# A change to a kernel

A Trainium2 kernel in raw Bass. Each change is traced through the code before it is run; then its result is given, and at the end why.

## The inputs

From the reference program:

~~~python
kernel_name = 'mk_conv_attn_hybrid_d4_conv_nchw512_r4_acbb0f'
~~~

The reference program's inputs, by name, type and shape:

~~~text
x: float32 [16, 128, 16, 16]
L0_conv_conv_w: float32 [32, 128, 1, 1]
L0_conv_conv_b: float32 [32]
L0_conv_conv_k_w: float32 [1, 2, 1, 1]
L0_conv_conv_k_b: float32 [1]
L0_conv_conv_k2_w: float32 [1, 2, 1, 1]
L0_conv_conv_k2_b: float32 [1]
L0_conv_conv_kernel_w: float32 [25, 1, 1, 1]
L0_conv_conv_kernel_b: float32 [25]
L0_conv_conv_kernel2_w: float32 [9, 1, 1, 1]
L0_conv_conv_kernel2_b: float32 [9]
L0_conv_adap_bias: float32 [32]
L0_conv_atrous_bias: float32 [32]
L0_conv_fuse_w: float32 [128, 64, 1, 1]
L0_conv_fuse_b: float32 [128]
L2_attn_Wq: float32 [128, 128]
L2_attn_bq: float32 [128]
L2_attn_Wk: float32 [128, 128]
L2_attn_bk: float32 [128]
L2_attn_Wv: float32 [128, 128]
L2_attn_bv: float32 [128]
L2_attn_Wo: float32 [128, 128]
L2_attn_bo: float32 [128]
L2_ffn_router_w: float32 [8, 128]
L2_ffn_w_gate: float32 [8, 128, 256]
L2_ffn_w_up: float32 [8, 128, 256]
L2_ffn_w_down: float32 [8, 256, 128]
L3_attn_Wq: float32 [128, 128]
L3_attn_Wkv: float32 [256, 128]
L3_ffn_Wg: float32 [128, 8]
L3_ffn_W: float32 [8, 128, 512]
L3_ffn_V: float32 [8, 128, 512]
L3_ffn_W2: float32 [8, 512, 128]
~~~

## The kernel

This version passes the check below. Parts that the changes do not touch are left out, as marked.

~~~python
from contextlib import ExitStack
import concourse.bass as bass
from concourse import mybir
F32 = mybir.dt.float32
F32R = mybir.dt.float32r
U32 = mybir.dt.uint32
I32 = mybir.dt.int32
ALU = mybir.AluOpType
ACT = mybir.ActivationFunctionType
AX_X = mybir.AxisListType.X
P = 128
N, C, H, W = 16, 128, 16, 16
PIX = H * W
TOK = N * PIX
# ... lines 15 to 45 left out
class Step:
    def __init__(self, i, c, width):
        self.i, self.c, self.width = i, c, width
    def __add__(self, d):
        return Step(self.i, self.c + d, self.width)
    @property
    def n(self):
        return self.width * self.i + self.c
    @property
    def round(self):
        return self.i + self.c // self.width
    @property
    def b(self):
        return self.c % 2
    @property
    def b4(self):
        return self.c % 4
    @property
    def reuses(self):
        return not (isinstance(self.i, int) and self.c < self.width)
def pipeline(eng, stages, items, width=4):
    lags = [lag for lag, _ in stages]
    start, end = max(lags) + width, items - 1 + min(lags)
    rounds = (end - start) // width
    def step(at, known=None):
        for lag, body in stages:
            item = None if known is None else known - lag
            if item is None or 0 <= item < items:
                body(at + -lag, item == 0, item == items - 1)
    for s in range(min(lags), start):
        step(Step(0, s, width), s)
    with eng.Fori(0, rounds) as i:
        for c in range(width):
# ... lines 79 to 84 stand in the diff
    Kit.used.clear()
    with nc.Block() as block:
        @block.gpsimd
        def _(pool):
            nc.gpsimd.sem_clear(range(numbers[0], numbers[-1] + 1))
def channel_means(nc, step, stats, out):
    step(nc.vector.tensor_tensor(out, stats[:, :, 1], stats[:, :, 4], ALU.add))
    return nc.vector.tensor_scalar(out, out, 0.5, None, ALU.mult)
def variances(nc, step, stats, tmp, out, count):
    step(nc.vector.tensor_tensor(tmp, stats[:, :, 1], stats[:, :, 4], ALU.subtract))
    step(nc.vector.scalar_tensor_tensor(tmp, tmp, 0.25, tmp, ALU.mult, ALU.mult))
    step(nc.vector.tensor_tensor(out, stats[:, :, 2], stats[:, :, 5], ALU.add))
    return nc.vector.scalar_tensor_tensor(out, out, 1.0 / count, tmp, ALU.mult, ALU.add)
def adaptive_conv(nc, top, x_dram, cw_dram, cb_dram, f1_dram, f2_dram, fuse_dram, ab_dram, fb_dram,
                  taps_dram, scal_dram):
    X, ps = top.X, top.ps
    with ExitStack() as ctx:
        k = Kit(nc, ctx)
        xn = top.T[:].rearrange("p t c -> p (t c)")
        cw = k.sb("cw", [P, P])
        cb = k.sb("cb", [P, 1])
        f1 = k.sb("f1", [P, P])
        f2 = k.sb("f2", [P, P])
        fuse = k.sb("fuse", [2 * CM, P])
        ab = k.sb("ab", [2 * CM, 1])
        fb = k.sb("fb", [P, 1])
        taps = k.sb("taps", [P, 4, TAP_TILES])
        scal = k.sb("scal", [P, 6])
        gavg = top.gavg
        stats = k.sb("stats", [P, N, 6])
# ... lines 115 to 145 left out
        def _(sp):
            for i in range(4):
                sp.dma_start(X[:, i * (TOK // 4):(i + 1) * (TOK // 4)],
                             x_dram[:, i * (TOK // 4):(i + 1) * (TOK // 4)]).then_inc(x_in[i], 16)
            for dst, src in ((cw, cw_dram), (cb, cb_dram), (f1, f1_dram), (f2, f2_dram), (fuse, fuse_dram),
                             (ab, ab_dram), (fb, fb_dram)):
                sp.dma_start(dst[:], src).then_inc(w_in, 16)
            sp.dma_start(taps[:], taps_dram).then_inc(taps_in, 16)
            sp.dma_start(scal[:], scal_dram.partition_broadcast(P)).then_inc(taps_in, 16)
# ... lines 155 to 170 left out
        def _(act):
# ... lines 172 to 175 left out
            def normed(pair):
# ... lines 177 to 181 left out
            def features(pair, b):
# ... lines 183 to 190 left out
            def lone_taps(pair):
                for a in range(2):
                    n = 2 * pair + a
                    act.wait_ge(wimg_used, n + 1)
                    for t in LONE:
                        last = nc.scalar.activation(wimg[:, a, t, :], f1[:], ACT.Copy,
                                                    scale=gk[:, 0, bass.ds(n, 1), t])
                    last.then_inc(lone_ready, 1)
            for pair in range(2):
                normed(pair)
# ... lines 201 to 203 left out
            with act.Fori(0, N // 4 - 1) as i:
                for b in range(2):
                    features(2 * i + b, b)
                    normed(2 * i + b + 2)
                    lone_taps(2 * i + b)
            for b in range(2):
                features(N // 2 - 2 + b, b)
                lone_taps(N // 2 - 2 + b)
        @block.tensor
        def _(pe):
# ... lines 214 to 223 left out
            def features(pair, b):
# ... lines 225 to 238 left out
            for b in range(2):
                features(b, b)
            keep_warm(nc, top, 3, 7, xn)
            with pe.Fori(0, N // 4 - 1) as i:
                for b in range(2):
# ... lines 244 to 247 left out
                    features(pair + 2, b)
# ... lines 249 to 254 left out
        def _(dve):
# ... lines 256 to 277 left out
            step(nc.vector.tensor_tensor(dev[:], mean_c[:], top.mean[:], ALU.subtract))
# ... lines 279 to 282 left out
            step(nc.vector.tensor_tensor(pooled[:], mean_c[:], top.mean[:], ALU.subtract))
# ... lines 284 to 341 left out
def box_conv(nc, top, load_next):
    X, T, ps = top.X, top.T, top.ps
    PH, PW = H + 2, W + 2
    with ExitStack() as ctx:
# ... lines 346 to 363 left out
        def _(sp):
            load_next(sp)
        @block.scalar
        def _(act):
# ... lines 368 to 371 left out
            def normed(at, first, last):
# ... lines 373 to 377 left out
            def tokens(at, first, last):
                act.wait_ge(tok_ps, at.n + 5)
                nc.scalar.activation(T[:, bass.ds(2 * at.n, 2), :].rearrange("p t c -> p (t c)"),
                                     ps[:, at.b4, 0:2 * P], ACT.Copy).then_inc(tok_ready, 1)
            pipeline(act, [(-2, normed), (1, tokens)], N)
        @block.gpsimd
        def _(pool):
# ... lines 385 to 390 left out
            pipeline(pool, [(0, middle)], N)
        @block.tensor
        def _(pe):
# ... lines 394 to 409 left out
            pipeline(pe, [(0, transpose)], N)
        @block.vector
        def _(dve):
# ... lines 413 to 419 left out
            step(nc.vector.tensor_tensor(dev[:], mean_c[:], top.mean[:], ALU.subtract))
# ... lines 421 to 434 left out
            def statistics(at, first, last):
                dve.wait_ge(tok_ready, at.n + 5)
                token_statistics(nc, top, at.n)
            pipeline(dve, [(0, row_sums), (3, statistics)], N)
def keep_warm(nc, top, products, bank, rhs=None):
    rhs = top.T[:].rearrange("p t c -> p (t c)") if rhs is None else rhs
    for _ in range(products):
# ... lines 442 to 447 left out
        step = Chain(dve, chain)
# ... lines 449 to 460 left out
def image_loop(eng, body):
    body(0, 0, True, False)
    with eng.Fori(0, (N - 2) // 2) as i:
        for b in (1, 2):
            body(2 * i + b, b % 2, False, False)
    body(N - 1, (N - 1) % 2, False, True)
class AttentionWeights:
    def __init__(self, k):
# ... lines 469 to 476 left out
        self.loaded = k.sem("attention_weights_in")
    def load(self, sp, wq, wk, wv, wo, bq, bk, bv, bo):
        for dst, src in ((self.wq, wq), (self.wk, wk)):
            sp.dma_start(dst[:].rearrange("p g c -> p (g c)"), src).then_inc(self.loaded, 16)
        for dst, src in ((self.wv, wv), (self.wo, wo), (self.bq, bq), (self.bk, bk), (self.bv, bv)):
            sp.dma_start(dst[:], src).then_inc(self.loaded, 16)
        for t in range(2):
            sp.dma_start(self.bo[:, t, :], bo.partition_broadcast(P)).then_inc(self.loaded, 16)
def softmax_attention(nc, top, weights):
# ... lines 486 to 490 left out
    with ExitStack() as ctx:
# ... lines 492 to 494 left out
        w_in = weights.loaded
# ... lines 496 to 538 left out
        def periods(eng, body):
            for n in range(2):
                body(n, n % 2, n)
            with eng.Fori(0, (N - 6) // 2) as i:
                for c in (2, 3):
                    body(2 * i + c, c % 2, None)
            for n in range(N - 4, N):
                body(n, n % 2, n)
# ... lines 547 to 551 left out
        def _(pool):
# ... lines 553 to 557 left out
            def splits(m, b, fresh=False):
# ... lines 559 to 565 left out
                nc.gpsimd.tensor_tensor(qa[:, b], q32[:, b], q_low[:], ALU.subtract).then_inc(qa_ready, 1)
# ... lines 567 to 571 left out
                nc.gpsimd.tensor_tensor(kl[:], k32[:, b], ka[:, b], ALU.subtract).then_inc(kl_ready, 1)
# ... lines 573 to 578 left out
            def normed(m, b):
                wait_apart(pool, xT_ps, m - 1, passed_pool)
                of_tile = lambda v: v[:, bass.ds(2 * m, 2)].unsqueeze(2).broadcast_to([P, 2, C])
                nc.gpsimd.tensor_tensor(xn[:, b], T[:, bass.ds(2 * m, 2), :], of_tile(top.ln_mean),
                                        ALU.subtract).then_inc(centred, 1)
# ... lines 584 to 587 left out
            normed(2, 0)
            def period(n, b, known):
                if image_exists(known, 3):
                    normed(n + 3, 1 - b)
# ... lines 592 to 595 left out
        def _(act):
# ... lines 597 to 601 left out
            def transposed(m, b):
                act.wait_ge(xT_ps, m + 1)
                nc.scalar.activation(xT[:, b, :], XT, ACT.Copy).then_inc(xT_ready, 1)
# ... lines 605 to 614 left out
            def values(m, b, first=False):
# ... lines 616 to 618 left out
                nc.scalar.activation(vaug[:, b, :, :, 1:1 + HD],
                                     V.rearrange("p (t h d) -> p t h d", t=2, d=HD), ACT.Copy).then_inc(v_ready, 1)
# ... lines 621 to 626 left out
            def unnormed(n):
                act.wait_ge(pv_ps, 2 * n + 2)
                nc.scalar.activation(heads_T[:], PV, ACT.Copy).then_inc(headsT_ready, 1)
# ... lines 630 to 822 left out
        def _(dve):
# ... lines 824 to 834 left out
            def normed(m, b):
                for t in range(2):
                    last = nc.vector.tensor_scalar(
                        xn[:, b, t, :], T[:, 2 * m + t, :],
                        top.ln_mean[:, 2 * m + t:2 * m + t + 1], top.ln_rstd[:, 2 * m + t:2 * m + t + 1],
                        ALU.subtract, ALU.mult)
# ... lines 841 to 851 left out
            def normalise(n):
# ... lines 853 to 859 left out
            def add_output(n):
                dve.wait_ge(out_ps, n + 1)
                dve.wait_ge(bo_added, n + 1)
                t = T[:, bass.ds(2 * n, 2), :].rearrange("p t c -> p (t c)")
                nc.vector.tensor_tensor(t, OUT, t, ALU.add).then_inc(tok_ready, 1)
            def statistics(n):
                dve.wait_ge(tok_ready, n + 1)
                token_statistics(nc, top, n)
            normed(0, 0)
            normed(1, 1)
# ... lines 870 to 874 left out
            def period(n, b, known):
# ... lines 876 to 881 left out
                if known != 0:
                    normalise(n - 1)
# ... lines 884 to 889 left out
                if known != 0:
                    add_output(n - 1)
                if image_exists(known, 1):
                    queries_low(n + 1, 1 - b, 0)
                if known != 0:
                    statistics(n - 1)
            periods(dve, period)
            normalise(N - 1)
            add_output(N - 1)
            statistics(N - 1)
def token_statistics(nc, top, n):
    for a in range(2):
        t = 2 * n + a
        last = nc.vector.bn_stats(top.ln_stats[:, bass.ds(t, 1), :].rearrange("p a s -> p (a s)"),
                                  top.T[:, bass.ds(t, 1), :].rearrange("p a c -> p (a c)"))
    return last
class Moe:
    E, TOP = 8, 2
    SLOT_TILES = (TOP * TOK + E * (P - 1)) // P
    def __init__(self, nc, k, hidden, tag):
        self.F = hidden
        self.tag = tag
        self.split = 2 * hidden > 512
        if self.split:
            self.w_high, self.w_low = (k.sb(f"{tag}_{s}", [P, self.E, 2 * hidden], F32R) for s in ("w_high", "w_low"))
        else:
            self.w_in = k.sb(f"{tag}_w_in", [P, self.E, 2 * hidden])
        self.w_out = k.sb(f"{tag}_w_out", [P, self.E, hidden // P, C])
        self.gather = k.sb(f"{tag}_gather", [P, self.SLOT_TILES], U32)
        self.scatter = k.sb(f"{tag}_scatter", [P, self.SLOT_TILES], U32)
        self.expert = k.sb(f"{tag}_expert", [P, self.SLOT_TILES], I32)
        self.weight = k.sb(f"{tag}_weight", [P, self.TOP, TILES])
        self.weights_in = k.sem(f"{tag}_weights_in")
        self.xn_dram = nc.dram_tensor(f"{tag}_normed", [TOK, C], F32, kind="Internal").ap()
        self.by_slot = not self.split
        if self.by_slot:
            self.slots = k.sb(f"{tag}_slots", [P, self.TOP, TILES], U32)
# ... lines 927 to 932 stand in the diff
        self.raw = k.sb("raw_weights", [P, 2, moe.F])
        self.loaded = [k.sem(f"raw_in{b}") for b in range(2)]
        self.high_ready, self.low_ready = k.sem("w_high_rd"), k.sem("w_low_rd")
    def piece(self, w, j):
        return w[:, j // 2, (j % 2) * self.moe.F:(j % 2 + 1) * self.moe.F]
    def load(self, sp, j):
# ... lines 939 to 950 stand in the diff
    EPS = 1e-6
    AW = C + NH
    with ExitStack() as ctx:
        k = Kit(nc, ctx)
        wq = k.sb("e_wq", [P, C])
        wkv = k.sb("e_wkv", [P, 2 * C])
        own = k.sb("e_own", [P, AW])
        xn = k.sb("e_xn", [P, 2, 2, C])
        xT = k.sb("e_xT", [P, 2, PIX])
        q_exp = k.sb("e_q_exp", [P, PIX])
        q_neg = k.sb("e_q_neg", [P, PIX])
        q = k.sb("e_q", [P, 2, PIX])
        k_exp = k.sb("e_k_exp", [P, 2, C])
        k_neg = k.sb("e_k_neg", [P, 2, C])
        kf = k.sb("e_k", [P, 2, 2, C])
        v = k.sb("e_v", [P, 2, 2, AW])
        kv = k.sb("e_kv", [P, 2, AW])
        inv = k.sb("e_inv", [P, 2, NH])
        heads = k.sb("e_heads", [P, 2, 2, C])
        w_in, chain, chain_pool, own_ready, ones_ready = (
            k.sem(f"e_{s}") for s in ("w_in", "chain", "chain_pool", "own_rd", "ones_rd"))
        xn_ready, xT_ps, xT_ready, q_ps, kv_ps, q_parts, kv_parts, qf_ready, kf_ready = (
            k.sem(f"e_{s}") for s in ("xn_rd", "xT_ps", "xT_rd", "q_ps", "kv_ps", "q_parts", "kv_parts",
                                      "qf_rd", "kf_rd"))
        shift = k.sb("e_shift", [P, 4, 2])
        rstd = k.sb("e_rstd", [P, 4, 2])
        stats = k.sb("e_stats", [P, 2, 6])
        mean_var = k.sb("e_mean_var", [P, 4, 2, 2])
        neg_mean = k.sb("e_neg_mean", [P, 4, 2])
        ys = k.sb("e_ys", [P, 4, 2, moe.TOP, C])
        ys_in = [k.sem(f"e_ys_in{b}") for b in range(4)]
        log_var = k.sb("e_log_var", [P, 2])
        log_ready = k.sem("e_log_rd")
        ys_read, first_added, stats_ready, aggregated, var_ready, rstd_ready, ln_ready = (
# ... lines 985 to 991 left out
        SUM = lambda b: ps[:, 4 * b + 2, 0:AW]
        OUT = lambda b: ps[:, 4 * b + 3, 0:2 * AW].rearrange("p (t c) -> p t c", t=2)
        block = ctx.enter_context(nc.Block())
        @block.sync
        def _(sp):
            sp.dma_start(wq[:], wq_dram).then_inc(w_in, 16)
            sp.dma_start(wkv[:], wkv_dram).then_inc(w_in, 16)
        @block.gpsimd
        def _(pool):
            step = Chain(pool, chain_pool)
            nc.gpsimd.memset(v[:, :, :, C:], 1.0).then_inc(ones_ready, 1)
            step(nc.gpsimd.memset(own[:], 1.0))
            for cols, within in ((own[:, 0:C].rearrange("p (h d) -> p h d", d=HD), [[0, HD]]), (own[:, C:], [])):
                step(nc.gpsimd.affine_select(out=cols, in_=cols, compare_op=ALU.is_ge, fill=0.0, base=0,
                                             pattern=[[-HD, NH]] + within, channel_multiplier=1))
                step(nc.gpsimd.affine_select(out=cols, in_=cols, compare_op=ALU.is_ge, fill=0.0, base=HD - 1,
                                             pattern=[[HD, NH]] + within, channel_multiplier=-1))
            nc.gpsimd.memset(top.pool_scratch[:], 0.0).then_inc(own_ready, 1)
            pool.sem_inc(tok_ready, 2)
            def gather(m, t):
                if m >= 4 and t == 0:
                    pool.wait_ge(ys_read, m - 3)
                for c in range(moe.TOP):
                    nc.gpsimd.indirect_dma_start(
                        ys[:, m % 4, t, c, :], None, moe.y_dram,
                        bass.IndirectOffsetOnAxis(ap=moe.slots[:, c, 2 * m + t:2 * m + t + 1],
                                                  axis=0)).then_inc(ys_in[m % 4], 16)
            def add_output(n):
                pool.wait_ge(heads_ready, n + 3)
                t = T[:, 2 * n:2 * n + 2, :]
                nc.gpsimd.tensor_tensor(t, t, heads[:, n % 2], ALU.add).then_inc(tok_ready, 1)
# ... lines 1023 to 1034 stand in the diff
            act.wait_ge(ones_ready, 1)
            act.sem_inc(q_parts, 2)
            act.sem_inc(kv_parts, 2)
            def norm_factors(at, first, last):
                act.wait_ge(var_ready, at.n + 1)
                nc.scalar.activation(log_var[:], mean_var[:, at.b4, :, 1], ACT.Ln, bias=top.eps5[:]).then_inc(log_ready, 1)
                act.wait_ge(log_ready, at.n + 1)
                nc.scalar.activation(rstd[:, at.b4, :], log_var[:], ACT.Exp, scale=-0.5).then_inc(rstd_ready, 1)
                act.wait_ge(rstd_ready, at.n + 1)
                for t in range(2):
                    ins = nc.scalar.activation(shift[:, at.b4, t:t + 1], neg_mean[:, at.b4, t:t + 1], ACT.Copy,
                                               scale=rstd[:, at.b4, t:t + 1])
                ins.then_inc(ln_ready, 1)
            def normed(at, first, last):
                act.wait_ge(ln_ready, at.n + 1)
                act.wait_ge(xT_ps, at.n + 1)
                for t in range(2):
                    ins = nc.scalar.activation(
                        xn[:, at.b, t, :], T[:, bass.ds(2 * at.n + t, 1), :].rearrange("p t c -> p (t c)"), ACT.Identity,
                        bias=shift[:, at.b4, t:t + 1], scale=rstd[:, at.b4, t:t + 1])
                ins.then_inc(xn_ready, 1)
            def transposed(at, first, last):
                act.wait_ge(xT_ps, at.n + 3)
                nc.scalar.activation(xT[:, at.b, :], XT(at.b), ACT.Copy).then_inc(xT_ready, 1)
            def parts(at, first, last):
                act.wait_ge(q_ps, at.n + 1)
                act.wait_ge(qf_ready, at.n + 2)
                nc.scalar.activation(q_neg[:], Q(at.b), ACT.Relu, scale=-1.0).then_inc(q_neg_ready, 1)
                act.wait_ge(kv_ps, at.n + 1)
                act.wait_ge(kf_ready, at.n + 2)
                nc.scalar.activation(k_neg[:], KV(at.b)[:, :, 0, :], ACT.Relu, scale=-1.0).then_inc(k_neg_ready, 1)
                act.wait_ge(q_neg_ready, at.n + 1)
                nc.scalar.activation(q_exp[:], q_neg[:], ACT.Exp, scale=-1.0).then_inc(q_parts, 1)
                act.wait_ge(sum_ps, at.n + 1)
# ... lines 1069 to 1075 stand in the diff
            pe.sem_inc(xT_ps, 2)
            pe.sem_inc(sum_ps, 2)
            pe.sem_inc(out_ps, 2)
            def transpose(at, first, last):
                pe.wait_ge(xn_ready, at.n + 1)
                pe.wait_ge(qf_ready, at.n + 1)
                for t in range(2):
                    ins = nc.tensor.transpose(XT(at.b)[:, t * P:(t + 1) * P], xn[:, at.b, t, :], ident[:])
                ins.then_inc(xT_ps, 1)
            def project(at, first, last):
                pe.wait_ge(xT_ready, at.n + 1)
                pe.wait_ge(kf_ready, at.n + 1)
                nc.tensor.matmul(Q(at.b), wq[:], xT[:, at.b, :], start=True, stop=True).then_inc(q_ps, 1)
                for t in range(2):
                    ins = nc.tensor.matmul(KV(at.b)[:, t].rearrange("p w c -> p (w c)"),
                                           xT[:, at.b, t * P:(t + 1) * P], wkv[:], start=True, stop=True)
                ins.then_inc(kv_ps, 1)
            def sum_tokens(at, first, last):
                pe.wait_ge(kf_ready, at.n + 3)
                pe.wait_ge(sum_ready, at.n + 1)
                for t in range(2):
                    ins = nc.tensor.matmul(SUM(at.b), kf[:, at.b, t, :], v[:, at.b, t, :], start=(t == 0), stop=(t == 1))
                ins.then_inc(sum_ps, 1)
            def output(at, first, last):
                pe.wait_ge(sum_ready, at.n + 3)
                pe.wait_ge(heads_ready, at.n + 1)
                for t in range(2):
                    ins = nc.tensor.matmul(OUT(at.b)[:, t, :], q[:, at.b, t * P:(t + 1) * P], kv[:, at.b, :],
                                           start=True, stop=True)
                ins.then_inc(out_ps, 1)
            pipeline(pe, [(-1, transpose), (0, project), (2, output), (1, sum_tokens)], N, 2)
        @block.vector
        def _(dve):
            dve.wait_ge(own_ready, 1)
            for s in (qf_ready, kf_ready, sum_ready, heads_ready):
                dve.sem_inc(s, 2)
            def moe_output(at, first, last):
                of_tile = lambda t: T[:, bass.ds(2 * at.n + t, 1), :].rearrange("p t c -> p (t c)")
                dve.wait_ge(ys_in[at.b4], 16 * 2 * moe.TOP * (at.round + 1))
                for c in range(moe.TOP):
                    for t in range(2):
                        ins = nc.vector.scalar_tensor_tensor(
                            of_tile(t), ys[:, at.b4, t, c, :], moe.weight[:, c, bass.ds(2 * at.n + t, 1)], of_tile(t),
                            ALU.mult, ALU.add)
                    ins.then_inc((first_added, ys_read)[c], 1)
                    dve.wait_ge((first_added, ys_read)[c], at.n + 1)
                for t in range(2):
                    ins = nc.vector.bn_stats(stats[:, t, :], of_tile(t))
                ins.then_inc(stats_ready, 1)
                dve.wait_ge(stats_ready, at.n + 1)
                for t in range(2):
                    ins = nc.vector.bn_aggr(mean_var[:, at.b4, t, :], stats[:, t, :])
                ins.then_inc(aggregated, 1)
                dve.wait_ge(aggregated, at.n + 1)
                nc.vector.tensor_scalar(neg_mean[:, at.b4, :], mean_var[:, at.b4, :, 0], -1.0, None,
                                        ALU.mult).then_inc(var_ready, 1)
            def features(at, first, last):
                dve.wait_ge(q_parts, at.n + 3)
                dve.wait_ge(out_ps, at.n + 1)
                nc.vector.scalar_tensor_tensor(q[:, at.b, :], Q(at.b), 0.0, q_exp[:], ALU.max,
                                               ALU.add).then_inc(qf_ready, 1)
                dve.wait_ge(kv_parts, at.n + 3)
                nc.vector.scalar_tensor_tensor(kf[:, at.b], KV(at.b)[:, :, 0, :], 0.0, k_exp[:], ALU.max,
                                               ALU.add).then_inc(kf_ready, 1)
            def sums(at, first, last):
                dve.wait_ge(sum_ps, at.n + 3)
                dve.wait_ge(out_ps, at.n + 1)
                nc.vector.tensor_tensor(kv[:, at.b, :], SUM(at.b), own[:], ALU.mult).then_inc(sum_ready, 1)
            def normalise(at, first, last):
                dve.wait_ge(out_ps, at.n + 3)
                nc.vector.tensor_scalar(inv[:], OUT(at.b)[:, :, C:], EPS, None, ALU.add).then_inc(inv_ready, 1)
                dve.wait_ge(inv_ready, 2 * at.n + 1)
                nc.vector.reciprocal(inv[:], inv[:]).then_inc(inv_ready, 1)
                dve.wait_ge(inv_ready, 2 * at.n + 2)
                dve.wait_ge(tok_ready, at.n + 1)
                for t in range(2):
                    ins = nc.vector.tensor_tensor(
                        heads[:, at.b, t, :].rearrange("p (h d) -> p h d", d=HD),
                        OUT(at.b)[:, t, 0:C].rearrange("p (h d) -> p h d", d=HD),
                        inv[:, t, :].unsqueeze(2).broadcast_to([P, NH, HD]), ALU.mult)
                ins.then_inc(heads_ready, 1)
# ... lines 1157 to 1163 stand in the diff
    TABLE = SLOT_TILES + SLOT_TILES % 2
    GROUP = 4
    NEVER = 4.0 * TOK
    def group_loop(eng, body):
        groups = TILES // GROUP
        body(0, 0, True, False)
        with eng.Fori(0, (groups - 2) // 2) as i:
            for b in (1, 2):
                body(2 * i + b, b % 2, False, False)
        body(groups - 1, (groups - 1) % 2, False, True)
    tag = moe.tag
    with ExitStack() as ctx:
        k = Kit(nc, ctx)
        sb = lambda name, shape, dt=F32: k.sb(f"{tag}_{name}", shape, dt)
        sem = lambda *names: [k.sem(f"{tag}_{s}") for s in names]
        router = sb("router", [P, E])
        xn = top.X[:].rearrange("p (t c) -> p t c", c=C)
        xT = sb("xT", [P, 2, GROUP * P])
        logits = sb("logits", [P, TILES, E])
        rest = sb("rest", [P, TILES, E])
        same = sb("same", [P, TILES, E])
        chosen = sb("chosen", [P, 2, TILES, E])
        both = sb("both", [P, TILES, E])
        best = sb("best", [P, 2, TILES])
        rank = sb("rank", [P, TILES])
        ratio = sb("ratio", [P, TILES])
        scan = sb("scan", [P, 2, TILES, E])
        total = sb("total", [P, TILES, E])
        place = sb("place", [P, TILES, E])
        beyond = sb("beyond", [P, E, TILES])
# ... lines 1194 to 1200 left out
        passed = sb("passed", [P, SLOT_TILES, E])
        tile_expert = sb("tile_expert", [P, SLOT_TILES])
# ... lines 1203 to 1206 left out
        before = sb("before", [P, P])
# ... lines 1208 to 1211 left out
        found = sb("found", [P, 2, SLOT_TILES])
        token = sb("token", [P, SLOT_TILES])
        empty = sb("empty", [P, SLOT_TILES])
        target = sb("target", [P, SLOT_TILES])
# ... lines 1216 to 1227 left out
        def _(sp):
            sp.dma_start(router[:], router_dram).then_inc(router_in, 16)
            groups = moe.xn_dram.rearrange("(p g t) c -> g p t c", p=P, t=GROUP)
            for g in range(TILES // GROUP):
                sp.wait_ge(xn_ready, g + 1)
                sp.dma_start(groups[g], xn[:, g * GROUP:(g + 1) * GROUP, :]).then_inc(xn_stored, 16)
            if not moe.split:
                sp.dma_start(moe.w_in[:], w_in_dram).then_inc(moe.weights_in, 16)
            sp.dma_start(moe.w_out[:], w_out_dram).then_inc(moe.weights_in, 16)
            sp.wait_ge(xn_stored, 16 * (TILES // GROUP))
# ... lines 1238 to 1250 left out
        def _(act):
            norm_on_scalar(act)
            act.sem_inc(logit_ready, 2)
            def copy_group(g, b):
                act.wait_ge(xT_ps, g + 1)
                act.wait_ge(logit_ps, g + 1)
                nc.scalar.activation(xT[:, b, :], ps[:, b, :], ACT.Copy).then_inc(xT_ready, 1)
            def copy_logits(g, b):
                act.wait_ge(logit_ps, g + 3)
                nc.scalar.activation(logits[:, bass.ds(g * GROUP, GROUP), :].rearrange("p t e -> p (t e)"),
                                     ps[:, 2 + b, 0:GROUP * E], ACT.Copy).then_inc(logit_ready, 1)
# ... lines 1262 to 1272 left out
            def columns(g, b, first, last):
                act.wait_ge(tile_ready, g + 1)
                act.wait_ge(table_ps, g + 1)
                for t in range(GROUP):
                    ins = nc.scalar.activation(column[:, b, t], tile_hot[:, b, t], ACT.Copy,
# ... lines 1278 to 1323 left out
        def _(dve):
            step = Chain(dve, chain)
            norm_on_vector(dve)
            with dve.Fori(0, 2) as i:
                for t in range(TILES // 2):
                    tile = i * (TILES // 2) + t
                    ins = nc.vector.tensor_scalar(
                        xn[:, bass.ds(tile, 1), :].rearrange("p t c -> p (t c)"),
                        T[:, bass.ds(tile, 1), :].rearrange("p t c -> p (t c)"),
                        top.ln_mean[:, bass.ds(tile, 1)], top.ln_rstd[:, bass.ds(tile, 1)], ALU.subtract, ALU.mult)
# ... lines 1334 to 1348 left out
            nc.vector.tensor_tensor(rank[:], best[:, 1], best[:, 0], ALU.subtract).then_inc(gap_ready, 1)
# ... lines 1350 to 1362 left out
            sums, shift = used[:], 1
            for i in range(3):
                dst = ends[:, i % 2]
                nc.vector.tensor_copy(dst[:, 0:shift], sums[:, 0:shift])
                step(nc.vector.tensor_tensor(dst[:, shift:], sums[:, shift:], sums[:, 0:E - shift], ALU.add))
                sums, shift = dst, 2 * shift
            step(nc.vector.tensor_tensor(base[:], sums, used[:], ALU.subtract))
            step(nc.vector.tensor_tensor(place[:], src, total[:], ALU.subtract))
# ... lines 1371 to 1394 left out
            step(nc.vector.tensor_tensor(passed[:], up_to[:, 0:SLOT_TILES].unsqueeze(2).broadcast_to([P, SLOT_TILES, E]),
                                         sums.unsqueeze(1).broadcast_to([P, SLOT_TILES, E]), ALU.is_ge))
# ... lines 1397 to 1403 left out
            step(nc.vector.tensor_copy(found[:], FOUND[:, :, 0:SLOT_TILES]))
            step(nc.vector.tensor_tensor(token[:], found[:, 0], found[:, 1], ALU.add))
            nc.vector.tensor_scalar(moe.gather[:], token[:], 1.0, 0.0, ALU.subtract, ALU.max)
# ... lines 1407 to 1410 left out
def experts(nc, top, moe, split=None):
    ps, ident = top.ps, top.ident
    F, SLOT_TILES = moe.F, moe.SLOT_TILES
    CHUNKS = F // P
    tag = moe.tag
    with ExitStack() as ctx:
# ... lines 1417 to 1420 left out
        xgT = sb("xgT", [P, 2, P], F32R if moe.split else F32)
        xgT_low = sb("xgT_low", [P, 2, P], F32R)
        silu = sb("silu", [P, 2, F])
        h = sb("h", [P, 2, F])
        hT = sb("hT", [P, 2, F])
        y = sb("y", [P, 4, C])
        gathered, scattered = (sem(*(f"{s}{b}" for b in range(4))) for s in ("gathered", "scattered"))
        xg_ps, xg_ready, gu_ps, silu_ready, h_ready, h_ps, hT_ready, y_ps, y_ready = sem(
            "xg_ps", "xg_rd", "gu_ps", "silu_rd", "h_rd", "h_ps", "hT_rd", "y_ps", "y_rd")
        xg_copied = sem("xg_copied")[0]
        if not moe.split:
            xg_copied = xg_ready
        GATE = lambda b: ps[:, 2 * b, 0:F]
        UP = lambda b: ps[:, 2 * b + 1, 0:F] if moe.split else ps[:, 2 * b, F:2 * F]
        XT = lambda b: ps[:, 6, b * P:(b + 1) * P]
        HT = lambda b: ps[:, 4 + b, 0:F]
        Y = lambda b: ps[:, 7, b * C:(b + 1) * C]
        block = ctx.enter_context(nc.Block())
        @block.gpsimd
        def _(pool):
            def gather(n):
                pool.wait_ge(xg_ps, n + 1)
                nc.gpsimd.indirect_dma_start(
                    xg[:, n % 4, :], None, moe.xn_dram,
                    bass.IndirectOffsetOnAxis(ap=moe.gather[:, n:n + 1], axis=0)).then_inc(gathered[n % 4], 16)
            def scatter(n):
                pool.wait_ge(y_ready, n + 3)
                nc.gpsimd.indirect_dma_start(
                    moe.y_dram, bass.IndirectOffsetOnAxis(ap=moe.scatter[:, n:n + 1], axis=0),
                    y[:, n % 4, :], None, bounds_check=TOK * moe.TOP - 1,
                    oob_is_err=False).then_inc(scattered[n % 4], 16)
            for step in range(-3, SLOT_TILES + 2):
                if step + 3 < SLOT_TILES:
# ... lines 1454 to 1469 stand in the diff
        def _(pe):
            keep_warm(nc, top, 3, 7)
            pe.wait_ge(moe.weights_in, (1 if moe.split else 2) * 16)
            pe.sem_inc(xg_ps, 4)
            pe.sem_inc(h_ps, 2)
            pe.sem_inc(gu_ps, 2)
            pe.sem_inc(y_ps, 2)
            expert = [pe.alloc_register(f"{tag}_expert{b}") for b in range(4)]
            nc.disable_value_cache = True
            def expert_of(at):
                return bass.RuntimeValue.of_register_unchecked(expert[at.b4]).with_bounds(min_val=0, max_val=moe.E - 1)
            def load_expert(at, first, last):
                pe.reg_load(expert[at.b4], moe.expert[0:1, bass.ds(at.n, 1)])
            def transpose_x(at, first, last):
                pe.wait_ge(gathered[at.b4], 16 * (at.round + 1))
                pe.wait_ge(xg_ready, at.n + 1)
                nc.tensor.transpose(XT(at.b), xg[:, at.b4, :], ident[:]).then_inc(xg_ps, 1)
            def gate_up(at, first, last):
                pe.wait_ge(xg_ready, at.n + 2)
                pe.wait_ge(h_ready, at.n + 1)
                of_expert = lambda w: w[:, bass.ds(expert_of(at), 1), :].rearrange("p e f -> p (e f)")
                if not moe.split:
                    ins = nc.tensor.matmul(ps[:, 2 * at.b, 0:2 * F], xgT[:, at.b, :], of_expert(moe.w_in),
                                           start=True, stop=True)
                else:
                    passes = ((xgT, moe.w_high), (xgT, moe.w_low), (xgT_low, moe.w_high))
                    for i, (x, w) in enumerate(passes):
                        for o, cols in ((GATE(at.b), slice(0, F)), (UP(at.b), slice(F, 2 * F))):
                            ins = nc.tensor.matmul(o, x[:, at.b, :], of_expert(w)[:, cols],
                                                   start=(i == 0), stop=(i == len(passes) - 1))
                ins.then_inc(gu_ps, 1)
            def transpose_h(at, first, last):
                pe.wait_ge(h_ready, at.n + 3)
                pe.wait_ge(hT_ready, at.n + 1)
                for c in range(CHUNKS):
                    ins = nc.tensor.transpose(HT(at.b)[:, c * P:(c + 1) * P], h[:, at.b, c * P:(c + 1) * P], ident[:])
                ins.then_inc(h_ps, 1)
            def down(at, first, last):
                pe.wait_ge(hT_ready, at.n + 3)
                pe.wait_ge(y_ready, at.n + 2)
                for c in range(CHUNKS):
                    ins = nc.tensor.matmul(Y(at.b), hT[:, at.b, c * P:(c + 1) * P],
                                           moe.w_out[:, bass.ds(expert_of(at), 1), c, :].rearrange("p e c -> p (e c)"),
                                           start=(c == 0), stop=(c == CHUNKS - 1))
                ins.then_inc(y_ps, 1)
            pipeline(pe, [(0, gate_up), (-1, load_expert), (-1, transpose_x), (1, transpose_h), (2, down)], SLOT_TILES)
            nc.disable_value_cache = False
        @block.scalar
        def _(act):
            if not moe.split:
                act.sem_inc(xg_ready, 1)
            act.sem_inc(hT_ready, 2)
            def gate(at, first, last):
                act.wait_ge(gu_ps, at.n + 3)
                act.wait_ge(h_ready, at.n + 1)
                nc.scalar.activation(silu[:, at.b, :], GATE(at.b), ACT.Silu).then_inc(silu_ready, 1)
            def copy_x(at, first, last):
                act.wait_ge(xg_ps, at.n + 5)
                nc.scalar.activation(xgT[:, at.b, :], XT(at.b), ACT.Copy).then_inc(xg_copied, 1)
            def copy_h(at, first, last):
# ... lines 1530 to 1536 stand in the diff
            dve.sem_inc(y_ready, 2)
            def hidden(at, first, last):
                dve.wait_ge(silu_ready, at.n + 1)
                dve.wait_ge(h_ps, at.n + 1)
                nc.vector.tensor_tensor(h[:, at.b, :], UP(at.b), silu[:, at.b, :], ALU.mult).then_inc(h_ready, 1)
            def result(at, first, last):
                dve.wait_ge(y_ps, at.n + 3)
                if at.reuses:
                    dve.wait_ge(scattered[at.b4], 16 * at.round)
                nc.vector.tensor_copy(y[:, at.b4, :], Y(at.b)).then_inc(y_ready, 1)
            def low_x(at, first, last):
                dve.wait_ge(xg_copied, at.n + 1)
                dve.wait_ge(gu_ps, at.n + 1)
                nc.vector.tensor_tensor(xgT_low[:, at.b, :], XT(at.b), xgT[:, at.b, :],
                                        ALU.subtract).then_inc(xg_ready, 1)
            low = []
# ... lines 1553 to 1559 stand in the diff
        k = Kit(nc, ctx)
        tag = moe.tag
        PARTS = 8
        STEP = TILES // PARTS
        ys = k.sb(f"{tag}_ys", [P, TILES, moe.TOP, C])
        ys_in = [k.sem(f"{tag}_ys_in{i}") for i in range(PARTS)]
        scaled, first_added, added, stored = (
            k.sem(f"{tag}_{s}") for s in ("scaled", "first_added", "added", "stored"))
        block = ctx.enter_context(nc.Block())
        @block.sync
        def _(sp):
            parts = moe.y_dram.rearrange("(p i t c) d -> i p t c d", t=STEP, p=P, c=moe.TOP)
            for i in range(PARTS):
                sp.dma_start(ys[:, i * STEP:(i + 1) * STEP], parts[i]).then_inc(ys_in[i], 16)
            if out is not None:
                out_parts = out.rearrange("(i t p) c -> i p t c", t=STEP, p=P)
                for i in range(PARTS):
                    sp.wait_ge(added, i + 1)
                    sp.dma_start(out_parts[i], T[:, i * STEP:(i + 1) * STEP, :]).then_inc(stored, 16)
                sp.wait_ge(stored, 16 * PARTS)
        @block.scalar
        def _(act):
            for i in range(PARTS):
                act.wait_ge(ys_in[i], 16)
                for t in range(i * STEP, (i + 1) * STEP):
                    ins = nc.scalar.activation(ys[:, t, 1], ys[:, t, 1], ACT.Copy, scale=moe.weight[:, 1, t:t + 1])
                ins.then_inc(scaled, 1)
        @block.gpsimd
        def _(pool):
            for i in range(PARTS):
                tiles = slice(i * STEP, (i + 1) * STEP)
# ... lines 1591 to 1594 left out
        def _(dve):
            def statistics(i):
# ... lines 1597 to 1599 left out
            for i in range(PARTS):
# ... lines 1601 to 1605 left out
                if out is None and i > 0:
                    statistics(i - 1)
            if out is None:
                statistics(PARTS - 1)
# ... lines 1610 to 1625 left out
def layouts(i):
    import numpy as np
    i = {k: np.asarray(v) for k, v in i.items()}
# ... lines 1629 to 1674 left out
    def expert_weights(gate, up, down):
        e, f, c = down.shape
        return (np.concatenate([gate, up], axis=2).transpose(1, 0, 2),
# ... lines 1678 to 1682 left out
    return {k: np.ascontiguousarray(v) for k, v in out.items()}
def program(nc, d, out):
    Kit.used.clear()
    with ExitStack() as ctx:
        top = Top(nc, ctx)
        adaptive_conv(nc, top, *[d[n] for n in ("x", "cw", "cb", "f1", "f2", "fuse", "ab", "fb", "taps", "scal")])
        with ExitStack() as attention:
            weights = AttentionWeights(Kit(nc, attention))
            box_conv(nc, top, lambda sp: weights.load(
                sp, *[d[n] for n in ("wq", "wk", "wv", "wo", "bq", "bk", "bv", "bo")]))
# ... lines 1693 to 1705 left out
def kernel(**inputs):
# ... lines 1707 to 1710 left out
    drams = {name: nc.dram_tensor(f"in_{name}", a.shape, mybir.dt.from_np(a.dtype), kind="ExternalInput").ap()
             for name, a in laid_out.items()}
    out = nc.dram_tensor("out_tokens", (TOK, C), F32, kind="ExternalOutput").ap()
    program(nc, drams, out)
    r = _run(nc, [{f"in_{name}": a for name, a in laid_out.items()}], core_ids=[0])
    tokens = r.results[0]["out_tokens"]
    return tokens.reshape(N, PIX, C).transpose(0, 2, 1).reshape(N, C, H, W)
~~~

## The check

Each version is built for the chip and then run in the instruction-level simulator with its race detector on. The run must end, and the outputs must be finite and agree with the reference within bounds. A version can fail by a data race, a semaphore race, a deadlock, NaN or inf, wrong values, a read of memory that it has not written, or a refusal by the build. The simulator fills memory that was never written with NaN and refuses most reads of bytes that still belong to an earlier tile. The race detector takes semaphore waits and drains, with what follows from them, as order. Queue order serves between TensorE's matmuls and transposes, except in the row-tile case below; on another engine it does not order a compute instruction's write after an earlier compute instruction's read, whatever the distance. It also counts as data races, when nothing orders them, two engines on one PSUM bank and 32-partition quadrant, reads included; two matmuls from different row tiles of one tiling mode into one bank and quadrant; and two Pool instructions in which different Q7 cores both read or both write the same 16 partitions, the cores being counted from each operand's start partition. A wait on an engine's compute instruction covers its earlier compute instructions. Most reads of SBUF or PSUM bytes last written under another tensor's name are refused, padding included.

## Change 1, to the kernel above

~~~diff
--- before.py
+++ after.py
@@ -79,6 +79,12 @@
             step(Step(i, start + c, width))
     for s in range(start + width * rounds, items + max(lags)):
         step(Step(0, s, width), s)
+def written_out(stages, items):
+    lags = [lag for lag, _ in stages]
+    for s in range(min(lags), items + max(lags)):
+        for lag, body in stages:
+            if 0 <= s - lag < items:
+                body(Step(0, s - lag, 4), s == lag, s - lag == items - 1)
 def clear_semaphores(nc):
     numbers = sorted(s.num for s in Kit.used)
     assert numbers[-1] - numbers[0] + 1 == len(numbers)
@@ -927,6 +933,7 @@
         rows = self.SLOT_TILES * P if self.by_slot else TOK * self.TOP
         self.y_dram = nc.dram_tensor(f"{tag}_results", [rows, C], F32, kind="Internal").ap()
 class WeightSplit:
+    EVERY = 4
     def __init__(self, nc, k, moe, w_in_dram):
         self.nc, self.moe, self.dram = nc, moe, w_in_dram
         self.pieces = 2 * moe.E
@@ -939,12 +946,22 @@
         if j >= 2:
             sp.wait_ge(self.low_ready, j - 1)
         sp.dma_start(self.raw[:, j % 2, :], self.piece(self.dram, j)).then_inc(self.loaded[j % 2], 16)
-    def divide(self, pool, j):
-        raw, high = self.raw[:, j % 2, :], self.piece(self.moe.w_high, j)
-        pool.wait_ge(self.loaded[j % 2], 16 * (j // 2 + 1))
-        self.nc.gpsimd.tensor_copy(high, raw).then_inc(self.high_ready, 1)
-        pool.wait_ge(self.high_ready, j + 1)
-        self.nc.gpsimd.tensor_tensor(self.piece(self.moe.w_low, j), raw, high, ALU.subtract).then_inc(self.low_ready, 1)
+    def high(self, act):
+        def body(at, first, last):
+            j = at.n // self.EVERY
+            if at.n % self.EVERY == 0 and j < self.pieces:
+                act.wait_ge(self.loaded[j % 2], 16 * (j // 2 + 1))
+                self.nc.scalar.activation(self.piece(self.moe.w_high, j), self.raw[:, j % 2, :],
+                                          ACT.Copy).then_inc(self.high_ready, 1)
+        return body
+    def low(self, dve):
+        def body(at, first, last):
+            j = at.n // self.EVERY
+            if at.n % self.EVERY == 2 and j < self.pieces:
+                dve.wait_ge(self.high_ready, j + 1)
+                self.nc.vector.tensor_tensor(self.piece(self.moe.w_low, j), self.raw[:, j % 2, :],
+                                             self.piece(self.moe.w_high, j), ALU.subtract).then_inc(self.low_ready, 1)
+        return body
 def linear_attention(nc, top, wq_dram, wkv_dram, moe):
     T, ps, ident = top.T, top.ps, top.ident
     NH, HD = 8, 16
@@ -1023,12 +1040,12 @@
             for m in range(2):
                 for t in range(2):
                     gather(m, t)
-            for m in range(N + 5):
+            for m in range(N + 6):
                 if m + 2 < N:
                     for t in range(2):
                         gather(m + 2, t)
-                if m >= 5:
-                    add_output(m - 5)
+                if m >= 6:
+                    add_output(m - 6)
         @block.scalar
         def _(act):
             nc.scalar.preload_act_table_set("natural_log_exp_and_others")
@@ -1069,7 +1086,7 @@
                 nc.scalar.activation(v[:, at.b, :, 0:C], KV(at.b)[:, :, 1, :], ACT.Copy)
                 act.wait_ge(k_neg_ready, at.n + 1)
                 nc.scalar.activation(k_exp[:], k_neg[:], ACT.Exp, scale=-1.0).then_inc(kv_parts, 1)
-            pipeline(act, [(-1, transposed), (0, parts), (-3, norm_factors), (-2, normed)], N, 4)
+            pipeline(act, [(-1, transposed), (-3, norm_factors), (-2, normed), (0, parts)], N, 4)
         @block.tensor
         def _(pe):
             pe.wait_ge(w_in, 2 * 16)
@@ -1157,7 +1174,7 @@
             def statistics(at, first, last):
                 dve.wait_ge(tok_ready, at.n + 3)
                 token_statistics(nc, top, at.n)
-            pipeline(dve, [(2, normalise), (0, features), (1, sums), (-3, moe_output), (3, statistics)], N, 4)
+            pipeline(dve, [(-4, moe_output), (2, normalise), (0, features), (1, sums), (3, statistics)], N, 4)
 def route(nc, top, moe, router_dram, w_in_dram, w_out_dram):
     T, ps, ident = top.T, top.ps, top.ident
     E, SLOT_TILES = moe.E, moe.SLOT_TILES
@@ -1454,16 +1471,19 @@
                     gather(step + 3)
                 if step >= 2 and not moe.by_slot:
                     scatter(step - 2)
-                if split and step >= 2 and step % 4 == 2 and step // 4 < split.pieces:
-                    split.divide(pool, step // 4)
             for b in range(4):
                 pool.wait_ge(scattered[b], 16 * ((SLOT_TILES - b + 3) // 4))
         if moe.by_slot:
             @block.sync
             def _(sp):
+                if split:
+                    split.load(sp, 0)
+                    split.load(sp, 1)
                 for n in range(SLOT_TILES):
-                    if split and n % 4 == 0 and n // 4 < split.pieces:
-                        split.load(sp, n // 4)
+                    if split and n % 4 == 3:
+                        j = n // 4 + 2
+                        if j < split.pieces:
+                            split.load(sp, j)
                     sp.wait_ge(y_ready, n + 3)
                     sp.dma_start(moe.y_dram[n * P:(n + 1) * P, :], y[:, n % 4, :]).then_inc(scattered[n % 4], 16)
         @block.tensor
@@ -1530,7 +1550,11 @@
                 act.wait_ge(h_ps, at.n + 3)
                 act.wait_ge(y_ps, at.n + 1)
                 nc.scalar.activation(hT[:, at.b, :], HT(at.b), ACT.Copy).then_inc(hT_ready, 1)
-            pipeline(act, [(0, gate), (-1, copy_x), (1, copy_h)], SLOT_TILES)
+            stages = [(0, gate), (-1, copy_x), (1, copy_h)]
+            if split:
+                written_out(stages + [(0, split.high(act))], SLOT_TILES)
+            else:
+                pipeline(act, stages, SLOT_TILES)
         @block.vector
         def _(dve):
             dve.sem_inc(h_ready, 2)
@@ -1553,7 +1577,11 @@
             if moe.split:
                 dve.sem_inc(xg_ready, 1)
                 low = [(-1, low_x)]
-            pipeline(dve, low + [(0, hidden), (2, result)], SLOT_TILES)
+            stages = low + [(0, hidden), (2, result)]
+            if split:
+                written_out(stages + [(0, split.low(dve))], SLOT_TILES)
+            else:
+                pipeline(dve, stages, SLOT_TILES)
 def combine(nc, top, moe, out):
     T = top.T
     with ExitStack() as ctx:
~~~

### Trace

1. Hunks in order.
   - `written_out`: unrolled form of `pipeline`, always `Step(0, s - lag, 4)`.
   - `WeightSplit`: `divide` on Pool becomes `high` on ScalarE and `low` on VectorE. It touches `raw`, `w_high`, `w_low`, `loaded`, `high_ready`, `low_ready`.
   - `linear_attention` Pool loop: `add_output` lag 5 becomes 6, range N + 6.
   - Its ACT stage list: `parts` moves to the end.
   - Its DVE list: `moe_output` goes from lag -3, fourth in the list, to lag -4, first. It touches `ys`, `stats`, `mean_var`, `neg_mean`, `T`.
   - `experts`: `divide` removed from Pool, SP loads 0 and 1 up front and then j = n // 4 + 2 at n % 4 == 3. ACT and DVE use `written_out` when `split` is set.

2. `written_out` indices. SLOT_TILES = (2·4096 + 8·127) // 128 = 9208 // 128 = 71. For `result`, item 4 has c = 4, so `reuses` is true, `round` is 1 and the wait is `scattered[0]` >= 16. Item 70 has round 17 and b4 = 2. Item 3 does not reuse. These equal the unrolled prologue values of `pipeline`, and stage order inside a step is kept.

3. Are all 16 pieces made? `high` runs at n = 4j and `low` at n = 4j + 2. For j = 15 these are 60 and 62, below 71. SP loads j = 2 at n = 3 and j = 15 at n = 55. Every piece is loaded and divided once.

4. Can `raw` be overwritten early? `load(2)` waits `low_ready` >= 1, which is `low(0)`. That waited `high_ready` >= 1, so both readers of slot 0 are finished. `loaded[0]` goes 16 (j=0), 32 (j=2). The second DMA is issued only after the first was waited for, so the counts cannot mix. The general wait `low_ready` >= j - 1 gives the same for j = 15. `low` reads `w_high` piece j after its wait. The VectorE operands are all in SBUF over 128 partitions and start in the same quadrant. The ScalarE copy writes F32R from F32, the kind of write `copy_x` makes for the split expert.

5. Can the SP chain deadlock? At n = 3 SP has passed `y_ready` >= 5 and needs `low(0)`, which stands at DVE s = 2, before `result(1)` at s = 3. `low(0)` needs `high(0)` at ACT s = 0, whose own wait is only for `load(0)`. For general j, the load at n = 4j - 5 needs `low(j-2)` at DVE s = 4j - 6. It is wanted by ACT at s = 4j. No cycle.

6. `pipeline` with lag -4 in linear attention: start = 3 + 4 = 7, end = 15 - 4 = 11, one round, s = 7..10. `moe_output` then gets items 11..14. The tail s = 11..18 gives item 15 at s = 11. Wait values use `round` = c // 4, which holds.

7. Does the Pool lag fit? `normalise(s-2)` waits `tok_ready` >= s - 1, i.e. `add_output(s-4)`, at Pool m = s + 2. Before it stands `gather(s+4)`, which waits `ys_read` >= s + 1, i.e. `moe_output(s)` from DVE step s - 4. `statistics(n)` at s = n + 3 needs `add_output(n)`, behind `gather(n+8)`, which needs `moe_output(n+4)` from DVE step n. No cycle, and the last call is `add_output(15)` at m = 21.

8. ACT order at s is now `transposed(s+1)`, `norm_factors(s+3)`, `normed(s+2)`, `parts(s)`. `norm_factors(s+3)` needs `moe_output(s+3)` at DVE s - 1. `normed(s+2)` needs `xT_ps` >= s + 3, i.e. `transpose(s)` at PE s - 1. That needs `features(s-2)`. All lie in earlier steps, so this order makes progress.

9. Slots of `mean_var` and `neg_mean`: four each, by `at.b4`. `moe_output(m)` rewrites the slot that `norm_factors(m-4)` reads on ACT (`mean_var[:, at.b4, :, 1]`, then `neg_mean[:, at.b4, ...]`). What orders the write after the read? No wait in `moe_output` names an ACT semaphore. It waits `ys_in`, `first_added`/`ys_read`, `stats_ready` and `aggregated`. Order must come from earlier DVE waits, namely `features`, which waits `q_parts` and `kv_parts`.

10. A middle trip, m = 9 at s = 5. DVE already passed `features(4)`, `kv_parts` >= 7, so ACT's `parts(4)` is complete. In ACT's list that follows `norm_factors(7)`, and so also `norm_factors(5)`, the reader of slot 1. Ordered.

11. First trips. `moe_output(0..3)` run at s = -4..-1 with no other DVE stage. At s = 0 the list begins with `moe_output(4)`, before `features(0)`. Slot 4 % 4 = 0. DVE has so far waited for `own_ready` (Pool), `ys_in` and its own semaphores only. For item 4 the `ys_in[0]` wait is 16·2·2·2 = 128. It is met by `gather(4)`, which waits `ys_read` >= 1, an increment of DVE itself. Pool has not waited for ACT there either, as its first `add_output` is at m = 6, after `gather(7)`.

12. Thus `nc.vector.bn_aggr(mean_var[:, 0, t, :], ...)` of item 4 has no path from ACT's `Ln` of `norm_factors(0)`. That read waits only `var_ready` >= 1, which orders it after item 0's write and not before item 4's. The same holds for item 4's write of `neg_mean[:, 0]` against the `shift` copies. Before the change, `moe_output(4)` stood at s = 1 behind `features(0)` and `features(1)`, which supplied the order.

13. Could items 5, 6 and 7 share it? `moe_output(5)` at s = 1 follows `features(0)`, whose waits cover ACT through `parts(0)`, after `norm_factors(3)`. Ordered. Only item 4 is exposed, but it is straight-line prologue code, met on every run. The Trainium skill's overview says engines run in parallel and synchronise only through semaphores, so nothing else supplies the order.

14. `ys` slot 0 for `gather(4)` is guarded by `ys_read`. `T` tiles 8 and 9 written by item 4 are not yet read by ACT. No fault in either.

15. Weighing. The weight division traces clean, and no deadlock was found. The certain fault is the missing write-after-read order on `mean_var` and `neg_mean` slot 0 between `moe_output(4)` on VectorE and `norm_factors(0)` on ScalarE. Values would probably still be right in time, because gathers are slow, but the race detector should report it. Forecast: a data race.

Verdict before the run: it fails with a data race (chance of passing: 6 in 100).

### Result

The version failed with a data race.

~~~text
RaceCondition: Single-core race (core 0)
WRITE(e_mean_var) without proper synchronization with prior op READ(e_mean_var) which is Activation instruction #684, but this WRITE is only synchronized with Activation instructions through #683.
Prior Instruction I-7320 : ACT Activation wait:S[e_var_rd]>=1 out=[dt.float32@e_log_var_set:[[2, 128], [1, 2]]] in=[dt.float32@e_mean_var_set+1:[[16, 128], [2, 2]], dt.float32@eps5_set:[[1, 128], [1, 1]], 1, 0] func=ActivationFunctionType.Ln  update:S[e_log_rd]++1
Current Instruction I-7940 : DVE BNStatsAggregate wait:S[e_stats_rd]>=5 out=[dt.float32@e_mean_var_set:[[16, 128], [1, 2]]] in=[dt.float32@e_stats_set:[[12, 128], [1, 6]]] 
~~~

## Trying a fix

Step 12 found this. I-7940 is the `bn_aggr` of item 4 (`e_stats_rd` >= 5). I-7320, Activation #684, is the `Ln` of item 0 (`e_var_rd` >= 1). `moe_output` needs its own wait on `ln_ready`, covering both readers of the slot.

~~~diff
--- before.py
+++ after.py
@@ -1141,4 +1141,6 @@
                 ins.then_inc(stats_ready, 1)
                 dve.wait_ge(stats_ready, at.n + 1)
+                if at.reuses:
+                    dve.wait_ge(ln_ready, (at + -3).n)
                 for t in range(2):
                     ins = nc.vector.bn_aggr(mean_var[:, at.b4, t, :], stats[:, t, :])
~~~

For item m the wait asks for m - 3 increments, so the `Ln` and both `shift` copies of item m - 4 have finished before either four-slot tensor is rewritten. Item 4 asks for 1. The factors waited for stand at ACT step m - 7, against DVE step m - 4, and need only earlier DVE work, so no cycle appears. The remaining risk is a second fault hidden by the first, in the moved weight division or a left-out line. Chance of passing: 85 in 100.

The patched version passed the check.

The pass confirms, in the simulator and not on a chip, that the `ln_ready` wait closes the race and that no further fault shows. It cures the fault. From item 5 on the order already came from `features`, so the wait repeats it there. Item 4 gives up the freedom to run `bn_aggr` before item 0's `shift` copies; the new lags and list orders all stay. The printed lines show no other place to mend.

## Why change 1 failed

The deciding rule is in the check's terms: only semaphore waits and drains, with what follows from them, order VectorE's write after ScalarE's read. In the passing kernel, lag -3 put item 4 at step 1, behind `features(0)` and `features(1)`, whose `kv_parts` waits covered the read. The Trainium skill's overview agrees that engines synchronise only through semaphores, so a chip could overwrite the variance early. How often that would happen is not run.

The trace in hindsight. The forecast of a data race was right, and steps 11 and 12 decided it. Recounted and holding: the `ys_in[0]` wait of 128, the one `pipeline` round over steps 7 to 10, and 9208 // 128 = 71.

The `neg_mean` pair of step 12 lacks the same order by the code, though the message does not report it; the `ln_ready` wait covers it too. The pass of the patched version bears out, in the simulator, the closings of steps 2 to 8 on the weight division, the SP loads and the Pool lag, though no run tested those hunks alone. The remark in step 15 that values would probably still be right was a guess, not run.

To carry over. When a software-pipelined stage moves earlier in lag or list order, check a middle trip and, in the prologue, the first item that reuses a slot. For each, name the wait by which, directly or through other waits, the writing engine has already seen the old slot's last reader on the other engine.
